# A change to a kernel

A Trainium2 kernel in raw Bass. Each change is traced through the code before it is run; then its result is given, and at the end why.

## The inputs

From the reference program:

~~~python
kernel_name = 'mk_cond_resid_d4_seqx_r8_055f47'
~~~

The reference program's inputs, by name, type and shape:

~~~text
x: float32 [8, 128, 512]
itok_B_2_6: int32 [8]
itok_B_1_7: int32 [8]
itok_B_0_23: int32 [8]
itok_Bx16_0_63: int32 [8, 16]
itok_B_207_1644: int32 [8]
L0_cond_W_gate: float32 [1376, 512]
L0_cond_W_up: float32 [1376, 512]
L0_cond_W_down: float32 [512, 1376]
L0_cond_A_gate: float32 [1, 16, 16, 512]
L0_cond_B_gate: float32 [1, 16, 1376, 16]
L0_cond_A_up: float32 [1, 16, 16, 512]
L0_cond_B_up: float32 [1, 16, 1376, 16]
L0_cond_A_down: float32 [1, 16, 16, 1376]
L0_cond_B_down: float32 [1, 16, 512, 16]
L1_cond_weight: float32 [512, 512]
L1_cond_bias: float32 [512]
L1_cond_lora_a_weights: float32 [8, 16, 512]
L1_cond_lora_b_weights: float32 [8, 512, 16]
L1_cond_scaling_factors: float32 [8]
L2_cond_W: float32 [512, 512]
L2_cond_b: float32 [512]
L2_cond_lora_As: float32 [32, 512, 16]
L2_cond_lora_Bs: float32 [32, 16, 512]
L3_cond_Wq: float32 [4096, 512]
L3_cond_Wk: float32 [1024, 512]
L3_cond_Wv: float32 [1024, 512]
L3_cond_Wo: float32 [512, 4096]
L3_cond_q_norm_w: float32 [128]
L3_cond_k_norm_w: float32 [128]
L3_cond_k_cache: float32 [64, 32, 8, 128]
L3_cond_v_cache: float32 [64, 32, 8, 128]
~~~

## The kernel

This version passes the check below. Parts that the changes do not touch are left out, as marked.

~~~python
from contextlib import ExitStack
import numpy as np
import concourse.bass as bass
from concourse import mybir
F32 = mybir.dt.float32
F32R = mybir.dt.float32r
I32 = mybir.dt.int32
ALU = mybir.AluOpType
ACT = mybir.ActivationFunctionType
AX = mybir.AxisListType
P = 128
B, S, H = 8, 128, 512
# ... lines 13 to 15 left out
FT = -(-F // P)
# ... lines 17 to 23 left out
D, HQ, HK = 128, 32, 8
REP = HQ // HK
PAGES, PSIZE, NPP = 64, 32, 16
L = NPP * PSIZE
LT = L // P
NK = L + S
JT = NK // P
G = 2
NPAIR = HK // G
HP = G * REP
NH = HP + G
# ... lines 35 to 37 left out
NEG = -1e30
TWO_PI = 2.0 * np.pi
FIRST = 1
ROUND = 1.5 * 2.0 ** 23
class Count:
    def __init__(self, sem, base=0):
        self.sem, self.base, self.n = sem, base, 0
# ... lines 45 to 47 left out
    def value(self, back=0):
        return self.base + (self.n - back)
def build_program(nc, a):
# ... lines 51 to 54 left out
    with ctx:
        def sem(name):
            return ctx.enter_context(nc.semaphore(name))
# ... lines 58 to 88 left out
        seq_f = tensor(ctx, "seq_f", [P, B])
# ... lines 90 to 141 left out
        w_raw3 = arena[:, 0:HP * H].rearrange("p (t h) -> p t h", t=HP)
        wkv_raw = arena[:, HP * H:(HP + 2 * G) * H].rearrange("p (t h) -> p t h", t=2 * G)
        pr_flat = arena[:, (HP + 2 * G) * H:(HP + 2 * G) * H + HP * NK]
        pr = pr_flat.rearrange("p (h k) -> p h k", h=HP)
# ... lines 146 to 194 left out
        def in_steps(eng, uses, step, prepare, use, between=None):
# ... lines 196 to 198 left out
            with eng.Fori(0, NLOOP) as i:
                uses.loop = [i * n for n in step]
# ... lines 201 to 204 left out
            uses.n = [n + (NLOOP - 1) * m for n, m in zip(uses.n, step)]
# ... lines 206 to 214 left out
        def tile(t, j):
            return t[:, j] if isinstance(j, int) else t[:, bass.ds(j, 1)].rearrange("p o n -> p (o n)")
# ... lines 217 to 225 left out
        gate_up_jobs = [j for i, t in enumerate((bgT, buT)) for j in spread((s_perm, i + 1), bgu_perm[i], FPART, FSUB, t[:, :])]
# ... lines 227 to 230 left out
        for i, t in enumerate((bdT, b1T)):
            late_jobs += spread((s_permo, i + 1), bo_perm[i], P, OSUB, t[:, :])
        def copy_jobs(eng, copy, which, uses, jobs):
            for i, (_, pieces, n, cols, dst) in enumerate(jobs):
                v = uses.take(i % 2)
                if i % 2 == which:
                    eng.wait_ge(m_full[which], v)
                    src = bank[which][0:n, 0:len(pieces) * P].rearrange("p (t c) -> p t c", c=P)
                    copy(dst, src[:, :, 0:cols]).then_inc(m_free[which], 1)
        def w12_dst(w, t):
            return w[:, :, :, t * P:(t + 1) * P]
        def gate_tile(name, j):
            return a[name][j * P:j * P + rows(j), :] if isinstance(j, int) else a[name][bass.ds(j * P, P), :]
        def down_tile(j):
            w = a["L0_cond_W_down"]
            return (w[:, j * P:j * P + rows(j)] if isinstance(j, int) else w[:, bass.ds(j * P, P)]).rearrange("(t p) f -> p t f", p=P)
        def load_gate_up(eng, j, buf):
            n = rows(j)
            for w, name in enumerate(("L0_cond_W_gate", "L0_cond_W_up")):
# ... lines 250 to 255 left out
        with nc.Block() as block:
            @block.sync
            def _(sp):
# ... lines 259 to 270 left out
                for c in range(2):
                    sp.wait_ge(s_xl, 2 * 2 * KT + (c + 1) * KT)
                    for i in range(c * BLK, (c + 1) * BLK):
                        for part in range(2):
                            sp.dma_start(x_scratch[i].rearrange("p (i k c) -> p i k c", i=2, k=KT)[:, part],
                                         xh[:, part, :, i * S:(i + 1) * S].bitcast(F32)).then_inc(s_xs, 16)
# ... lines 277 to 283 left out
            def _(pool):
# ... lines 285 to 291 left out
                nc.gpsimd.affine_select(hot16[:, :], hot16[:, :], [[-R, B]], ALU.is_ge, 0.0, base=0,
                                        channel_multiplier=1).then_inc(s_const, 1)
                nc.gpsimd.affine_select(hot32[:, :], hot32[:, :], [[-PSIZE, P // PSIZE]], ALU.is_ge, 0.0, base=0,
                                        channel_multiplier=1).then_inc(s_const, 1)
                pool.wait_ge(s_const, 7)
                nc.gpsimd.affine_select(hot16[:, :], hot16[:, :], [[R, B]], ALU.is_ge, 0.0, base=R - 1,
                                        channel_multiplier=-1).then_inc(s_const, 1)
                nc.gpsimd.affine_select(hot32[:, :], hot32[:, :], [[PSIZE, P // PSIZE]], ALU.is_ge, 0.0, base=PSIZE - 1,
                                        channel_multiplier=-1).then_inc(s_const, 1)
                def gather(dst, index, src, done):
                    nc.gpsimd.indirect_dma_start(
                        dst, None, src, bass.IndirectOffsetOnAxis(ap=index, axis=0)).then_inc(done, 16)
# ... lines 304 to 306 left out
                for i, name in enumerate(("L0_cond_B_gate", "L0_cond_B_up")):
# ... lines 308 to 315 left out
                for i, (index, src) in enumerate(((row_d, a["L0_cond_B_down"].rearrange("l a (p j) r -> (l a p) (j r)", j=OSUB)),
# ... lines 317 to 330 left out
            def _(pe):
# ... lines 332 to 336 left out
                def fill(i, pieces, n, cols):
                    begin(i)
                    for c, piece in enumerate(pieces):
# ... lines 340 to 343 left out
                def jobs_of(jobs):
                    for i, (wait, pieces, n, cols, _) in enumerate(jobs):
# ... lines 346 to 365 left out
                for c in range(2):
                    for i, w in enumerate((agT, auT)):
# ... lines 368 to 376 left out
                def gate_use(j, buf):
# ... lines 378 to 382 left out
                    for c in range(2):
                        if not isinstance(j, int) or j:
                            pe.wait_ge(s_act, j * 2 + (c - 1))
                        for w, t in enumerate((tg, tu)):
# ... lines 387 to 396 left out
                for c in range(2):
# ... lines 398 to 401 left out
                    def down_use(j, buf):
                        n = rows(j)
                        first, end = (isinstance(j, int) and j == e for e in (0, FT - 1))
                        pe.wait_ge(m_free[buf], uses.value(buf))
                        pe.wait_ge(s_al, j + (c * FT + 1))
                        ins = nc.tensor.matmul(tail[c][:, :], ad_ring[0:n, buf, :], tile(act, j)[0:n, half(c)], start=first, stop=end)
                        if end:
                            ins.then_inc(s_tf, 1)
                        for h in range(KT):
                            last = both_parts(quarter(h), lambda i: wdT[0:n, buf, i, h * P:(h + 1) * P], lambda i: act_hl[0:n, buf, i, :], first)
# ... lines 412 to 426 left out
                for n, (aT, w, bT, t) in enumerate(((lambda k: a1T[:, k, :], w1T, b1T, tu),
# ... lines 428 to 451 left out
            def _(act_e):
                ac = nc.scalar
                uses = Uses()
                for i, n in enumerate(("itok_B_2_6", "itok_B_1_7", "itok_B_0_23")):
# ... lines 456 to 461 left out
                def high(i, dst, src):
                    act_e.wait_ge(m_full[i], uses.take(i))
                    uses.take(2)
                    ac.copy(dst, src).then_inc(s_hi, 1)
                for c in range(2):
                    for k in range(KT):
                        act_e.wait_ge(m_full[k % 2], uses.take(k % 2))
                        ac.copy(xT[:, k, half(c)], bank[k % 2][:, :])
                        ac.copy(xh[:, 0, k, half(c)], bank[k % 2][:, :]).then_inc(m_free[k % 2], 1)
                copy_jobs(act_e, ac.copy, 0, uses, early_jobs)
                copy_jobs(act_e, ac.copy, 0, uses, gate_up_jobs)
                for i in range(2):
                    act_e.wait_ge(m_free[i], uses.value(i))
                def gate_prepare(j, buf):
# ... lines 476 to 480 left out
                    for w, t in enumerate((bgT, buT)):
                        cols = t[:, j * P:j * P + n] if isinstance(j, int) else t[:, bass.ds(j * P, P)]
                        last = ac.copy(b_ring[:, buf, w, 0:n], cols)
                    last.then_inc(s_ring, 1)
                def gate_use(j, buf):
                    n = rows(j)
                    for c in range(2):
                        act_e.wait_ge(s_gu, j * 2 + (c + 1))
                        ac.activation(silu[0:n, c, :], wide[c][0:n, 0:TB], ACT.Silu).then_inc(s_si, 1)
                in_steps(act_e, uses, GATE_STEP, gate_prepare, gate_use, lambda: copy_jobs(act_e, ac.copy, 0, uses, late_jobs))
# ... lines 491 to 496 left out
                def updated(n, c):
                    for h in range(KT):
                        act_e.wait_ge(s_x1, 2 * KT * n + KT * c + h + 1)
                        ac.copy(xh[:, 0, h, half(c)], xT[:, h, half(c)]).then_inc(s_xh, 1)
                for c in range(2):
                    def down_prepare(j, buf):
# ... lines 503 to 505 left out
                        ac.copy(ad_ring[0:n, buf, :], tile(adT, j)[0:n, :])
                        ac.copy(act_hl[0:n, buf, 0, :], tile(act, j)[0:n, half(c)]).then_inc(s_ah, 1)
# ... lines 508 to 510 left out
                        elif c == 0:
# ... lines 512 to 520 left out
                for i in range(2):
                    last = ac.activation(trig_out[:, i, :, :], trig_in[:, i, :, :], ACT.Sin)
# ... lines 523 to 526 left out
                for i in range(B):
                    v = uses.take(i % 2)
                    if i % 2 == 0:
                        act_e.wait_ge(m_full[0], v)
                        ac.copy(x_tok[:, i, :], bank[0][:, :]).then_inc(m_free[0], 1)
            @block.vector
            def _(dve):
                step = Count(s_dve)
                uses = Uses()
                def then(ins):
                    step.inc(ins)
                    dve.wait_ge(s_dve, step.value())
# ... lines 539 to 544 left out
                for i in range(3):
                    last = v.tensor_tensor(own[:, i, :], adapters[:, i, :], hot16[:, :], ALU.mult)
                then(last)
                then(v.tensor_reduce(own1[:, 0:3], own[:, :, :], AX.X, ALU.add))
                v.tensor_copy(own_slot[:, :], own1[:, 1:2])
                for i in range(3):
                    v.scalar_tensor_tensor(row_r[:, i:i + 1], own1[:, i:i + 1], float(R), lane16[:, :], ALU.mult, ALU.add)
                v.tensor_scalar(row_f[:, :], adapters[:, 0, :], float(FPART), lane_f[:, 0:1], ALU.mult, ALU.add)
                v.tensor_scalar(row_d[:, :], adapters[:, 0, :], float(P), lane_f[:, 0:1], ALU.mult, ALU.add)
                v.tensor_scalar(row_o[:, :], adapters[:, 1, :], float(P), lane_f[:, 0:1], ALU.mult, ALU.add)
                for k in range(KT):
                    v.tensor_scalar(row_i[:, :, k], adapters[:, 2, :], float(H), float(k * P), ALU.mult, ALU.add)
                for g in range(P // PSIZE):
                    last = v.tensor_scalar(picked[:, :, g], table[:, :, :, g].rearrange("p b t -> p (b t)"),
                                           hot32[:, g:g + 1], None, ALU.mult)
                then(last)
                then(v.tensor_reduce(kv_f[:, :], picked[:, :, :], AX.X, ALU.add))
                v.tensor_scalar(kv_f[:, :], kv_f[:, :], float(PSIZE), None, ALU.mult)
                then(v.tensor_copy(own1[:, 3:4], lane32[:, :]))
                v.tensor_scalar(row_kv[:, :], kv_f[:, :], own1[:, 3:4], float(NPAIR), ALU.add, ALU.mult)
                then(v.tensor_scalar(row_i[:, :, :], row_i[:, :, :], lane_f[:, 0:1], None, ALU.add))
                v.tensor_scalar(mask0[:, :], hot16[:, :], SCALE0, None, ALU.mult)
                v.tensor_scalar(mask2[:, :], hot16[:, :], SCALE2, None, ALU.mult).then_inc(s_rows, 1)
# ... lines 568 to 577 left out
                def mask_rows(dst, t, c, mask):
                    masks.n += 1
                    dve.wait_ge(s_tf, masks.value())
                    v.tensor_tensor(dst[:, half(c)].rearrange("p (b c) -> p b c", b=BLK), tail[t][:, :].rearrange("p (b c) -> p b c", b=BLK),
                                    mask[:, c * BLK:(c + 1) * BLK].rearrange("p (b o) -> p b o", o=1).to_broadcast([P, BLK, S]),
                                    ALU.mult).then_inc(s_mask, 1)
                order(0)
                for c in range(2):
                    for i, t in enumerate((tg, tu)):
# ... lines 587 to 597 left out
                def gate_use(j, buf):
                    n = rows(j)
                    for c in range(2):
                        dve.wait_ge(s_si, j * 2 + (c + 1))
                        v.tensor_tensor(tile(act, j)[0:n, half(c)], silu[0:n, c, :], wide[c][0:n, TB:2 * TB], ALU.mult).then_inc(s_act, 1)
                in_steps(dve, uses, GATE_STEP, gate_prepare, gate_use, lambda: copy_jobs(dve, v.tensor_copy, 1, uses, late_jobs))
                dve.wait_ge(s_scale, 16)
                then(v.tensor_scalar(mask1[:, :], hot16[:, :], scale1[:, 0:1], None, ALU.mult))
# ... lines 606 to 608 left out
                def update(n, c, bias):
                    dve.wait_ge(s_grp, 2 * KT * n + KT * c + KT)
                    for h in range(KT):
                        if bias is None:
                            ins = v.tensor_tensor(xT[:, h, half(c)], quarter(h), xT[:, h, half(c)], ALU.add)
                        else:
                            ins = v.scalar_tensor_tensor(xT[:, h, half(c)], quarter(h), bias[:, h:h + 1], xT[:, h, half(c)], ALU.add, ALU.add)
# ... lines 616 to 637 left out
                v.tensor_copy(seq_f[:, :], seqlens[:, :])
                then(v.tensor_scalar(pos[:, :], seqlens[:, :], lane_f[:, 0:1], None, ALU.add))
                angle, turned = trig_out[:, 0, :, :], trig_out[:, 1, :, :]
                for b in range(B):
                    last = v.tensor_scalar(angle[:, b, :], freq[:, :], pos[:, b:b + 1], None, ALU.mult)
                then(last)
# ... lines 644 to 646 left out
                for i, shift in ((0, 0.0), (1, 0.25)):
                    red = trig_in[:, i, :, :]
                    then(v.tensor_scalar(turned, angle, 1.0 / TWO_PI, shift, ALU.mult, ALU.add))
                    then(v.tensor_scalar(turned, turned, ROUND, ROUND, ALU.add, ALU.subtract))
                    then(v.scalar_tensor_tensor(red, turned, -float(c1), angle, ALU.mult, ALU.add))
                    then(v.scalar_tensor_tensor(red, turned, -float(c2), red, ALU.mult, ALU.add))
                    then(v.scalar_tensor_tensor(red, turned, -float(c3), red, ALU.mult, ALU.add))
                    then(v.tensor_scalar(red, red, shift * TWO_PI, 3.1415925, ALU.add, ALU.min))
                    then(v.tensor_scalar(red, red, -3.1415925, None, ALU.max))
                v.tensor_scalar(turned[:, 0, 0:1], pos[:, 0:1], 0.0, None, ALU.mult).then_inc(s_trig, 1)
# ... lines 657 to 666 left out
                for i in range(2):
                    w1 = normw[:, i:i + 1, 0:hd].to_broadcast([P, B, hd])
                    w2 = normw[:, i:i + 1, hd:D].to_broadcast([P, B, hd])
                    v.tensor_tensor(rope_all[:, :, i, 0, 0:hd], cos, w1, ALU.mult)
                    v.tensor_tensor(rope_all[:, :, i, 0, hd:D], cos, w2, ALU.mult)
                    v.scalar_tensor_tensor(rope_all[:, :, i, 1, 0:hd], sin, -1.0, w2, ALU.mult, ALU.mult)
                    last = v.tensor_tensor(rope_all[:, :, i, 1, hd:D], sin, w1, ALU.mult)
# ... lines 674 to 684 left out
        build_attention(nc, a, ctx, tensor, sem, bank, wide, tail, ident, seq_f, row_kv, prime, w_raw3, wkv_raw, pr, s_w, s_ropest, x_scratch, rope_scratch, out)
def load_projections(nc, a, pair, w_raw, wkv_raw, loaded):
    rows = HP * D
    nc.gpsimd.dma_start(w_raw, a["L3_cond_Wq"][bass.ds(pair * rows, rows)].rearrange("(t p) h -> p t h", p=P)).then_inc(loaded, 16)
    for i, w in enumerate(("L3_cond_Wk", "L3_cond_Wv")):
        nc.gpsimd.dma_start(wkv_raw[:, i * G:(i + 1) * G, :],
                            a[w][bass.ds(pair * (G * D), G * D)].rearrange("(t p) h -> p t h", p=P)).then_inc(loaded, 16)
def build_attention(nc, a, ctx, tensor, sem, bank, wide, tail, ident, seq_f, row_kv, prime, w_raw3, wkv_raw, pr, s_w, s_ropest, x_scratch, rope_scratch, out):
    QW = HP * D
# ... lines 694 to 697 left out
    woT = tensor(ctx, "woT", [P, 2, HP, H], F32R)
# ... lines 699 to 705 left out
    rb = tensor(ctx, "rb", [P, REP + G, D])
    qT = tensor(ctx, "qT", [P, G, REP * S], F32R)
    kT = tensor(ctx, "kT", [P, G, NK], F32R)
    prT = tensor(ctx, "prT", [P, 2, JT, REP * S], F32R)
    oT = tensor(ctx, "oT", [P, 2, G, REP * S], F32R)
# ... lines 711 to 714 left out
    bias = tensor(ctx, "bias", [P, NK])
# ... lines 716 to 719 left out
    mx = tensor(ctx, "mx", [P, HP])
    nm = tensor(ctx, "nm", [P, HP])
    den = tensor(ctx, "den", [P, HP])
    rden = tensor(ctx, "rden", [P, HP])
# ... lines 724 to 731 left out
    s_rowskv = sem("pair_rows_ready")
    s_carry = sem("pool_waits_carried")
    s_keyno = sem("key_numbers_made")
    s_step = sem("dve_step3")
    s_wo = sem("out_weights_loaded")
    s_wohi = sem("out_weights_high_part_ready")
    s_whi = sem("weights_high_part_ready")
    s_vnew = sem("new_values_copied")
    s_vhi = sem("values_high_part_ready")
    s_vs = sem("values_split")
    s_phi = sem("probs_high_part_ready")
    s_kc = sem("new_keys_copied")
    s_q0 = sem("first_queries_copied")
    s_q1 = sem("second_queries_copied")
    s_rope = sem("rotated")
    s_sfull = sem("scores_full")
    s_sfree = sem("scores_masked")
# ... lines 749 to 755 stand in the diff
    s_yadd = sem("out_share_added")
    s_out = sem("out_share_stored")
    s_added = sem("last_shares_added")
    s_ohi = sem("values_high_part_copied")
    t_full = [sem(f"probs_transposed{i}") for i in range(2)]
    t_free = [sem(f"probs_copied{i}") for i in range(2)]
    j_full = sem("new_probs_transposed")
    j_free = sem("new_probs_copied")
    c_full = [sem(f"chunk_full{i}") for i in range(2)]
    c_free = [sem(f"chunk_free{i}") for i in range(2)]
    NWJ = HP + 2 * G
    WC = NWJ // 2
    WO = HP // 2
    FRONT, BACK = (4, 4), (1, 0)
    TURN = [FRONT[i] + BACK[i] for i in range(2)]
    PRE = [WC + WO + FRONT[i] for i in range(2)]
    PAIRC = [WC + WO + B * TURN[i] for i in range(2)]
    def weight_jobs():
        for t in range(HP):
# ... lines 775 to 783 left out
    def turns(eng, turn):
        turn(0, 0, [WC, WC], True, False, "out", False, True)
        with eng.Fori(0, NPAIR - 1) as pair:
            with eng.Fori(0, B - 2) as last:
                turn(pair, last + 1, [pair * PAIRC[i] + last * TURN[i] + PRE[i] for i in range(2)], True, True, None, True, True)
            turn(pair, B - 1, [pair * PAIRC[i] + ((B - 2) * TURN[i] + PRE[i]) for i in range(2)], True, True, "next", True, False)
            turn(pair + 1, 0, [pair * PAIRC[i] + ((B - 1) * TURN[i] + PRE[i] + WC) for i in range(2)], True, True, "out", False, True)
        pair = NPAIR - 1
        with eng.Fori(0, B - 2) as last:
            turn(pair, last + 1, [last * TURN[i] + (pair * PAIRC[i] + PRE[i]) for i in range(2)], True, True, None, True, True)
        turn(pair, B - 1, [pair * PAIRC[i] + (B - 2) * TURN[i] + PRE[i] for i in range(2)], True, True, None, True, False)
        turn(NPAIR, 0, [pair * PAIRC[i] + (B - 1) * TURN[i] + PRE[i] for i in range(2)], False, True, None, False, False)
    def head(h):
        i = h if h < REP else h + G
        return slice(i, i + 1)
    def chunks(extra, h):
        if extra == "next":
            return [(i, job) for i, job in enumerate(weight_jobs()) if i * HP // NWJ == h]
        return [(h, out_job(h))] if extra == "out" else []
    with nc.Block() as block:
# ... lines 804 to 810 stand in the diff
            nc.gpsimd.memset(tick[:, 1:3], 0.0).then_inc(s_keyno, 1)
            pool.wait_ge(s_keyno, 2)
            NCARRY = 1 + 6 * B
            def carry(n):
                pool.wait_ge(s_carry, n + FIRST)
                nc.gpsimd.tensor_tensor(tick[:, 2:3], tick[:, 1:2], tick[:, 1:2], ALU.add).then_inc(s_carry, 1)
            def loads(pair, b, n):
                u = unit(pair, b)
                pool.wait_ge(s_rowskv, pair + FIRST)
                pool.wait_ge(s_sfull, u * HP + 1)
                pool.wait_ge(s_vs, u + FIRST)
                carry(n)
                nc.gpsimd.tensor_copy(rows_now[:, :], row_kv[:, bass.ds(b * LT, LT)]).then_inc(s_rowsnow, 1)
                pool.wait_ge(s_rowsnow, u + 1)
                carry(n + 1)
                pool.wait_ge(s_ropest, 16)
                nc.gpsimd.dma_start(rope[:, :, :].rearrange("p i d -> p (i d)"),
                                    rope_scratch[bass.ds(b, 1)].rearrange("o p n -> (o p) n")).then_inc(s_ropel, 16)
                for t in range(LT):
                    nc.gpsimd.indirect_dma_start(k_raw[:, t, :], None, k_rows,
                                                 bass.IndirectOffsetOnAxis(ap=rows_now[:, t:t + 1], axis=0)).then_inc(s_k, 16)
                for t in range(LT):
                    nc.gpsimd.indirect_dma_start(v_raw[:, t, :], None, v_rows,
                                                 bass.IndirectOffsetOnAxis(ap=rows_now[:, t:t + 1], axis=0)).then_inc(s_v, 16)
            def load_x(b):
                nc.gpsimd.dma_start(xTb[:, :, :, :].rearrange("p i k c -> p (i k c)"),
                                    x_scratch[bass.ds(b, 1)].rearrange("o p n -> (o p) n")).then_inc(s_xt, 16)
            def add_share(u, b, n):
                pool.wait_ge(s_yadd, u + 1 + FIRST)
                carry(n)
                nc.gpsimd.dma_start(out[bass.ds(b, 1)].rearrange("o p h -> (o p) h"), y[:, :], accum_op=ALU.add).then_inc(s_out, 16)
            def split_values(pair, b, n, then_x, shared=True):
# ... lines 843 to 845 left out
                pool.wait_ge(s_sfree, u * HP + FIRST)
                carry(n)
                nc.gpsimd.iota(bias[:, 0:L], [[1, L]], base=0, channel_multiplier=0,
                               allow_small_or_imprecise_dtypes=True).then_inc(s_keyno, 1)
                if then_x is not None:
# ... lines 851 to 853 left out
                pool.wait_ge(s_pv, u * G + FIRST)
                pool.wait_ge(s_vnew, u + 1)
                pool.wait_ge(s_v, u * (16 * LT) + 16 * LT)
                carry(n + (1 if then_x is None else 2))
# ... lines 858 to 860 left out
            def load_output(pair, n):
                pool.wait_ge(s_whi, pair * NWJ + HP)
                carry(n)
                nc.gpsimd.dma_start(wo_raw, a["L3_cond_Wo"][:, bass.ds(pair * QW, QW)].rearrange("(t p) e -> p t e", p=P)).then_inc(s_wo, 16)
            def turn(pair, b, n, share, then_x, then_load=None):
# ... lines 866 to 868 left out
                if share is not None:
# ... lines 870 to 888 left out
                add_share(unit(pair + 1, 0) - 2, B - 2, m + 3)
                split_values(pair + 1, 0, m + 4, 1)
                turn(pair + 1, 1, m + 7, B - 1, 2)
            pair = NPAIR - 1
            with pool.Fori(0, B - 3) as b:
                turn(pair, b + 2, b * 6 + (pair * NCARRY + START), b, b + 3)
            turn(pair, B - 1, pair * NCARRY + (START + 6 * (B - 3)), B - 3, None)
            n = pair * NCARRY + (START + 6 * (B - 2) - 1)
            for i in (2, 1):
                add_share(NPAIR * B - i, B - i, n + 2 - i)
                pool.wait_ge(s_out, 16 * (NPAIR * B - i + 1))
                nc.gpsimd.memset(tick[:, 3:4], 0.0).then_inc(s_added, 1)
        @block.tensor
        def _(pe):
            def turn(pair, b, before, front, back, extra, projected, ahead):
                n, u = unit(pair, b), unit(pair, b - 1)
                full = [Count(c, before[i]) for i, c in enumerate(c_full)]
                def begin(i):
# ... lines 907 to 912 stand in the diff
                    for step in range(first, first + count):
                        k, (x_part, w_part) = step // 3, PASSES[step % 3]
                        last = nc.tensor.matmul(bank[i][:, :], xTb[:, x_part, k, :], w[:, w_part, k, :],
                                                start=(step == 0), stop=(step == NPROD - 1))
# ... lines 917 to 928 stand in the diff
                        last = nc.tensor.transpose(bank[i][:, c * P:(c + 1) * P], piece, ident[:, :])
                    full[i].inc(last)
# ... lines 931 to 937 stand in the diff
                    last.then_inc(t_full[w], 1)
                def sums(g, j):
                    for v_part, p_part in ((0, 0), (0, 1), (1, 0)):
                        last = nc.tensor.matmul(tail[g][:, :], vt[:, v_part, j, g * D:(g + 1) * D], prT[:, p_part, j, :],
                                                start=(j == 0 and v_part + p_part == 0), stop=(j == JT - 1 and v_part == 1))
                    return last
                def values(g, w):
                    pe.wait_ge(t_free[w], u * G + g + 1 + FIRST)
                    for j in (2 * w, 2 * w + 1):
                        sums(g, j)
                def values_new(g):
                    if g == 0:
                        pe.wait_ge(j_free, u + 1)
                    else:
                        begin(0)
                    sums(g, JT - 1).then_inc(s_pv, 1)
                def score(h):
                    if h < 2:
                        pe.wait_ge(t_free[h], n * G + FIRST)
                        pe.wait_ge(s_sfree, n * HP + FIRST)
                    else:
                        pe.wait_ge(s_sfree, n * HP + (h - 1) + FIRST)
                    g, i = h // REP, h % REP
# ... lines 961 to 967 left out
                if projected:
                    for i in range(2):
                        full[i].n += 1
                elif front:
                    begin(0)
                    begin(1)
                    pe.wait_ge(s_xt, n * 16 + 16)
                    for i, w in first_two:
                        project(i, w)
                if back:
                    pe.wait_ge(s_sfree, u * HP + HP + FIRST)
                    probs_wide(0, 0)
                    probs_wide(0, 1)
                    pe.wait_ge(s_o, u * G + FIRST)
                    for c, piece in enumerate(probs_of(0, JT - 1)):
                        last = nc.tensor.transpose(tail[1][:, c * P:(c + 1) * P], piece, ident[:, :])
                    last.then_inc(j_full, 1)
                if front:
                    project(0, wqT[:, :, :, REP * D:QW])
                if back:
                    pe.wait_ge(s_yadd, u + FIRST)
# ... lines 989 to 996 stand in the diff
                    pe.wait_ge(s_k, n * (16 * LT) + 16 * LT)
                    transposes(1, [k_raw[:, t, 0:D] for t in range(LT)])
                if back:
                    values(1, 0)
                    values(1, 1)
                    values_new(1)
                if front:
                    transposes(0, [k_raw[:, t, D:2 * D] for t in range(LT)])
                def output(h0, m):
                    for h in range(h0, h0 + m):
                        if h % REP == 0:
                            pe.wait_ge(s_o, u * G + h // REP + 1 + FIRST)
                        for o_part, w_part in ((0, 0), (0, 1), (1, 0)):
                            last = nc.tensor.matmul(tail[0][:, :], oT[:, o_part, h // REP, (h % REP) * S:(h % REP + 1) * S], woT[:, w_part, h, :],
                                                    start=(h == 0 and o_part + w_part == 0), stop=(h == HP - 1 and o_part == 1))
                    return last
                if back:
                    output(0, REP)
                if front:
                    pe.wait_ge(s_rope, n * G + 1 + FIRST)
                    transposes(1, [ra[:, i, :] for i in range(REP)])
                if back:
                    output(REP, REP).then_inc(s_y, 1)
                if front:
                    transposes(0, [ra[:, REP + i, :] for i in range(G)])
                    pe.wait_ge(s_rope, n * G + 2 + FIRST)
                    transposes(1, [ra[:, REP + G + i, :] for i in range(REP)])
                    rotated = full[1].value()
                    begin(0)
                    for h in range(HP):
                        if h == REP:
                            pe.wait_ge(c_free[1], rotated + FIRST)
                        score(h)
                        for i, (pieces, _) in chunks(extra, h):
                            if i == 0:
# ... lines 1032 to 1041 stand in the diff
                pe.wait_ge(c_free[i % 2], full[i % 2].value() + FIRST)
                for c, piece in enumerate(pieces):
                    last = nc.tensor.transpose(bank[i % 2][:, c * P:(c + 1) * P], piece, ident[:, :])
                full[i % 2].inc(last)
            turns(pe, turn)
        @block.scalar
        def _(act):
            ac = nc.scalar
            def high_weights(count, src, i, dst, done):
                act.wait_ge(c_full[i], count)
                ac.copy(dst[:, 0], src[:, :].rearrange("p (t c) -> p t c", t=KT)).then_inc(done, 1)
            def turn(pair, b, before, front, back, extra, projected, ahead):
                n, u = unit(pair, b), unit(pair, b - 1)
                full0 = Count(c_full[0], before[0])
                def arrive():
                    full0.n += 1
                    act.wait_ge(c_full[0], full0.value())
                def squares(i, h0, m):
                    for h in range(m):
                        head = bank[i][:, h * D:(h + 1) * D]
                        last = ac.activation(head, head, ACT.Square, accum_out=ss[:, h0 + h:h0 + h + 1])
                    last.then_inc(c_free[i], 1)
                def high(bank_no, nth, dst, src):
                    act.wait_ge(c_full[bank_no], before[bank_no] + nth)
                    ac.copy(dst, src).then_inc(s_high, 1)
                def high_probs(g, w):
                    act.wait_ge(t_full[w], u * G + g + 1)
                    ac.copy(prT[:, 0, 2 * w:2 * w + 2, :], wide[w][:, :].rearrange("p (j c) -> p j c", j=2)).then_inc(s_phi, 1)
                def copy_values(g):
                    act.wait_ge(s_pv, u * G + g + 1 + FIRST)
                    ac.copy(oT[:, 0, g, :], tail[g][:, :]).then_inc(s_ohi, 1)
                def exponential(h):
                    act.wait_ge(s_nm, n * HP + h + 1)
# ... lines 1075 to 1083 stand in the diff
                    act.wait_ge(s_rope, n * G + FIRST)
# ... lines 1085 to 1090 stand in the diff
                    act.wait_ge(j_full, u + 1)
                    ac.copy(prT[:, 0, JT - 1, :], tail[1][:, :]).then_inc(s_phi, 1)
                    for h in range(HP - 2, HP):
                        normalise(u, h)
                if front:
                    act.wait_ge(s_q0, n + 1)
                    squares(1, 0, REP)
                    arrive()
                    ac.copy(qk[:, REP + G:NH, :], bank[0][:, :].rearrange("p (h d) -> p h d", d=D)).then_inc(s_q1, 1)
                    act.wait_ge(s_q1, n + 1)
                    squares(0, REP + G, REP)
                if back:
                    high_probs(1, 0)
                    high_probs(1, 1)
                    arrive()
                    ac.copy(prT[:, 0, JT - 1, :], bank[0][:, :]).then_inc(s_phi, 1)
                    copy_values(0)
                own = BACK[0] if back else 0
                if front:
                    high(1, 2, kT[:, 0, 0:L], bank[1][:, :])
                if back:
                    copy_values(1)
                if front:
                    high(0, 3 + own, kT[:, 1, 0:L], bank[0][:, :])
                    high(1, 3, qT[:, 0, :], bank[1][:, :])
                    high(0, 4 + own, kT[:, :, L:NK], bank[0][:, 0:G * S].rearrange("p (g c) -> p g c", g=G))
                    high(1, 4, qT[:, 1, :], bank[1][:, :])
                if back:
                    act.wait_ge(*((s_keyno, n + 3) if front else (s_added, 1)))
                    act.wait_ge(s_y, u + 1)
                    ac.copy(y[:, :], tail[0][:, :]).then_inc(s_yadd, 1)
                if front:
                    for h in range(HP):
                        for i, (_, dst) in chunks(extra, h):
# ... lines 1125 to 1132 stand in the diff
        @block.vector
# ... lines 1134 to 1140 stand in the diff
                                ALU.subtract).then_inc(c_free[i % 2], 1)
            def turn(pair, b, before, front, back, extra, projected, ahead):
                n, u = unit(pair, b), unit(pair, b - 1)
                full1 = Count(c_full[1], before[1])
                at = Count(s_step, n * NSTEP)
                def then(ins):
                    at.inc(ins)
                    dve.wait_ge(s_step, at.value())
                def arrive():
                    full1.n += 1
                    dve.wait_ge(c_full[1], full1.value())
                def root():
                    dve.wait_ge(c_free[0], before[0] + 2 + FIRST)
                    x_, y_, t_ = var[:, :], rs[:, :], nt[:, :]
                    then(v.tensor_scalar(x_, ss[:, :], 1.0 / D, EPS, ALU.mult, ALU.add))
                    then(v.tensor_scalar(y_.bitcast(I32), x_.bitcast(I32), -0.5, float(0x5F3759DF), ALU.mult, ALU.add))
                    for _ in range(3):
                        then(v.tensor_tensor(t_, y_, y_, ALU.mult))
                        then(v.scalar_tensor_tensor(t_, t_, -0.5, x_, ALU.mult, ALU.mult))
                        then(v.scalar_tensor_tensor(y_, t_, 1.5, y_, ALU.add, ALU.mult))
                    v.tensor_scalar(q_scale[:, 0, :], y_, SCALE, None, ALU.mult)
                    then(v.tensor_scalar(q_scale[:, 1, :], y_, -SCALE, None, ALU.mult))
                def rotate(h0, m0, kinds):
                    for k0, m, kind in kinds:
                        q, o, s = qk[:, k0:k0 + m, :], ra[:, k0:k0 + m, :], rb[:, k0 - h0:k0 - h0 + m, :]
                        cos_w, sin_w = (rope[:, 2 * kind + i:2 * kind + i + 1, :] for i in range(2))
                        v.tensor_tensor(o, q, cos_w.to_broadcast([P, m, D]), ALU.mult)
                        v.tensor_tensor(s[:, :, 0:half], q[:, :, half:D], sin_w[:, :, 0:half].to_broadcast([P, m, half]), ALU.mult)
                        last = v.tensor_tensor(s[:, :, half:D], q[:, :, 0:half], sin_w[:, :, half:D].to_broadcast([P, m, half]), ALU.mult)
                    then(last)
# ... lines 1171 to 1173 left out
                    v.tensor_tensor(prT[:, 1, 2 * w:2 * w + 2, :], wide[w][:, :].rearrange("p (j c) -> p j c", j=2),
                                    prT[:, 0, 2 * w:2 * w + 2, :], ALU.subtract).then_inc(t_free[w], 1)
                def low_new(g):
                    dve.wait_ge(s_phi, u * 6 + 3 * g + 3)
                    src, done = (bank[0], c_free[0]) if g else (tail[1], j_free)
                    v.tensor_tensor(prT[:, 1, JT - 1, :], src[:, :], prT[:, 0, JT - 1, :], ALU.subtract).then_inc(done, 1)
                def halves(t):
                    return t.rearrange("p (c k) -> p c k", c=2)
                def low(nth, i, dst, src, high_part):
                    dve.wait_ge(s_high, n * 5 + nth)
                    v.tensor_tensor(dst, src, high_part, ALU.subtract).then_inc(c_free[i], 1)
                def mask_max(h):
                    dve.wait_ge(s_sfull, n * HP + h + 1 + HP)
                    v.memset(tick[:, 0:1], 0.0)
                    scores = wide[h % 2][:, :].rearrange("p (c k) -> p c k", c=2)[:, :, 0:NK // 2]
                    v.tensor_tensor_reduce(halves(pr[:, h, :]), scores, halves(bias[:, :]), 1.0, -3.0e38, ALU.add, ALU.max,
                                           mx[:, h:h + 1]).then_inc(s_sfree, 1)
                    dve.wait_ge(s_sfree, n * HP + h + 1 + FIRST)
# ... lines 1192 to 1198 stand in the diff
                if front:
                    arrive()
                    v.tensor_copy(qk[:, 0:REP, :], bank[1][:, :].rearrange("p (h d) -> p h d", d=D)).then_inc(s_q0, 1)
                if back:
                    low_probs(0, 0)
                    low_probs(0, 1)
                    low_new(0)
                if front:
                    dve.wait_ge(s_ropel, n * 16 + 16)
# ... lines 1208 to 1213 stand in the diff
                    low_new(1)
                    low_values(0)
                if front:
                    root()
                    keys = ra[:, REP:REP + G, :]
                    v.tensor_tensor(keys, keys, rs[:, REP:REP + G].rearrange("p (h o) -> p h o", o=1).to_broadcast([P, G, D]), ALU.mult).then_inc(s_rope, 1)
                if back:
                    low_values(1)
# ... lines 1222 to 1229 stand in the diff
                    low(5, 1, qT_low[:, 1, :], bank[1][:, :], qT[:, 1, :])
                if extra == "next":
# ... lines 1232 to 1238 stand in the diff
                            if extra == "next":
                                low_weights(s_whi, pair * NWJ + (NWJ + i + 1), i, dst)
                            else:
                                low_weights(s_wohi, pair * HP + (i + 1), i, dst)
                        if h >= 2:
                            reciprocal(h - 2)
                    reciprocal(HP - 2)
                    reciprocal(HP - 1)
                    assert at.n == NSTEP, at.n
            for i, (_, dst) in enumerate(weight_jobs()):
                low_weights(s_whi, i + 1, i, dst)
            turns(dve, turn)
_NAMES = ["x", "itok_B_2_6", "itok_B_1_7", "itok_B_0_23", "itok_Bx16_0_63", "itok_B_207_1644",
          "L0_cond_W_gate", "L0_cond_W_up", "L0_cond_W_down", "L0_cond_A_gate", "L0_cond_B_gate", "L0_cond_A_up",
          "L0_cond_B_up", "L0_cond_A_down", "L0_cond_B_down", "L1_cond_weight", "L1_cond_bias", "L1_cond_lora_a_weights",
          "L1_cond_lora_b_weights", "L1_cond_scaling_factors", "L2_cond_W", "L2_cond_b", "L2_cond_lora_As",
          "L2_cond_lora_Bs", "L3_cond_Wq", "L3_cond_Wk", "L3_cond_Wv", "L3_cond_Wo", "L3_cond_q_norm_w",
# ... lines 1256 to 1267 left out
~~~

## The check

Each version is built for the chip and then run in the instruction-level simulator with its race detector on. The run must end, and the outputs must be finite and agree with the reference within bounds. A version can fail by a data race, a semaphore race, a deadlock, NaN or inf, wrong values, a read of memory that it has not written, or a refusal by the build. The simulator fills memory that was never written with NaN and refuses most reads of bytes that still belong to an earlier tile.

## Change 1, to the kernel above

~~~diff
--- before.py
+++ after.py
@@ -749,7 +749,7 @@
     s_nm = sem("negative_max_ready")
     s_exp = sem("exp_done")
     s_rden = sem("denominator_ready")
-    s_p = sem("probs_ready")
+    s_p = [sem(f"probs_ready{i}") for i in range(G)]
     s_pv = sem("values_summed")
     s_o = sem("values_copied")
     s_y = sem("out_share_full")
@@ -804,7 +804,7 @@
         @block.gpsimd
         def _(pool):
             for i, primed in enumerate((s_rowskv, s_vs, s_pv, s_carry, c_free[0], c_free[1], t_free[0], t_free[1],
-                                        s_sfree, s_o, s_yadd, s_rope, s_p)):
+                                        s_sfree, s_o, s_yadd, s_rope, s_p[0], s_p[1])):
                 nc.gpsimd.memset(prime[:, i:i + 1], 0.0).then_inc(primed, FIRST)
             nc.gpsimd.memset(prime[:, 15:16], 0.0).then_inc(s_sfull, HP)
             nc.gpsimd.memset(bias[:, L:NK], 0.0).then_inc(s_keyno, 1)
@@ -907,6 +907,7 @@
                     pe.wait_ge(c_free[i], full[i].value() + FIRST)
                 PASSES = ((0, 0), (0, 1), (1, 0))
                 NPROD = KT * len(PASSES)
+                AHEAD = [0] + [1 + 3 * h for h in range(HP - 1)] + [2 * NPROD]
                 def project(i, w, first=0, count=NPROD):
                     if first == 0:
                         begin(i)
@@ -917,12 +918,14 @@
                     if first + count == NPROD:
                         full[i].inc(last)
                 first_two = ((0, wkvT), (1, wqT[:, :, :, 0:REP * D]))
-                def project_ahead(part, parts):
-                    count = 2 * NPROD // parts
-                    which, first = divmod(part * count, NPROD)
-                    if part == 0:
+                def project_ahead(first, end):
+                    if first == 0:
                         pe.wait_ge(s_xt, n * 16 + 32)
-                    project(*first_two[which], first, count)
+                    while first < end:
+                        which, step = divmod(first, NPROD)
+                        count = min(end - first, NPROD - step)
+                        project(*first_two[which], step, count)
+                        first += count
                 def transposes(i, pieces):
                     begin(i)
                     for c, piece in enumerate(pieces):
@@ -931,7 +934,7 @@
                 def probs_of(g, j):
                     return [pr[:, g * REP + i, j * P:(j + 1) * P] for i in range(REP)]
                 def probs_wide(g, w):
-                    pe.wait_ge(s_p, u * HP + (g + 1) * REP + FIRST)
+                    pe.wait_ge(s_p[g], u * REP + REP + FIRST)
                     pe.wait_ge(t_free[w], u * G + g + FIRST)
                     for c, piece in enumerate(probs_of(g, 2 * w) + probs_of(g, 2 * w + 1)):
                         last = nc.tensor.transpose(wide[w][:, c * P:(c + 1) * P], piece, ident[:, :])
@@ -989,8 +992,8 @@
                     pe.wait_ge(s_vs, u + 1 + FIRST)
                     values(0, 0)
                     values(0, 1)
+                    probs_wide(1, 0)
                     values_new(0)
-                    probs_wide(1, 0)
                     probs_wide(1, 1)
                     transposes(0, probs_of(1, JT - 1))
                 if front:
@@ -1032,10 +1035,9 @@
                                 pe.wait_ge(*((s_w, pair * 48 + 96) if extra == "next" else (s_wo, pair * 16 + 16)))
                             transposes(i % 2, pieces)
                         if ahead and extra is None:
-                            project_ahead(h, HP)
+                            project_ahead(AHEAD[h], AHEAD[h + 1])
                     if ahead and extra == "out":
-                        for i, (to, w) in enumerate(first_two):
-                            project_ahead(i, 2)
+                        project_ahead(0, 2 * NPROD)
             full = [Count(c) for c in c_full]
             pe.wait_ge(s_w, 48)
             for i, (pieces, _) in enumerate(weight_jobs()):
@@ -1075,9 +1077,9 @@
                     ac.activation(pr[:, h, :], pr[:, h, :], ACT.Exp, bias=nm[:, h:h + 1], scale=q_scale[:, 0, head(h)],
                                   accum_out=den[:, h:h + 1]).then_inc(s_exp, 1)
                 def normalise(of, h):
-                    act.wait_ge(s_rden, of * HP + h + 1)
-                    ac.activation(pr[:, h, :], pr[:, h, :], ACT.Copy, scale=rden[:, h:h + 1]).then_inc(s_p, 1)
-                if front:
+                    act.wait_ge(s_rden, of * REP + h - REP + 1)
+                    ac.activation(pr[:, h, :], pr[:, h, :], ACT.Copy, scale=rden[:, h:h + 1]).then_inc(s_p[1], 1)
+                def new_keys_values(n):
                     arrive()
                     act.wait_ge(s_vs, n + FIRST)
                     ac.copy(v_raw[:, LT, :], bank[0][:, G * D:2 * G * D]).then_inc(s_vnew, 1)
@@ -1085,6 +1087,10 @@
                     ac.copy(qk[:, REP:REP + G, :], bank[0][:, 0:G * D].rearrange("p (h d) -> p h d", d=D)).then_inc(s_kc, 1)
                     act.wait_ge(s_kc, n + 1)
                     squares(0, REP, G)
+                if projected:
+                    full0.n += 1
+                elif front:
+                    new_keys_values(n)
                 if back:
                     high_probs(0, 0)
                     high_probs(0, 1)
@@ -1125,8 +1131,11 @@
                             done = TURN if back else FRONT
                             high_weights(before[i % 2] + (done[i % 2] + i // 2 + 1), bank[i % 2], i % 2, dst, s_whi if extra == "next" else s_wohi)
                         exponential(h)
-                        if h >= 2:
+                        if h >= REP + 2:
                             normalise(n, h - 2)
+                        if ahead and h == (REP + 1 if extra is None else HP - 1):
+                            full0.n = (TURN if back else FRONT)[0] + (WO if extra else 0)
+                            new_keys_values(n + 1)
             for i, (_, dst) in enumerate(weight_jobs()):
                 high_weights(i // 2 + 1, bank[i % 2], i % 2, dst, s_whi)
             turns(act, turn)
@@ -1134,7 +1143,7 @@
         def _(dve):
             v = nc.vector
             half = D // 2
-            NSTEP = 16
+            NSTEP = 20
             def low_weights(ready, count, i, dst):
                 dve.wait_ge(ready, count)
                 v.tensor_tensor(dst[:, 1], bank[i % 2][:, :].rearrange("p (t c) -> p t c", t=KT), dst[:, 0],
@@ -1192,7 +1201,12 @@
                     v.tensor_scalar(nm[:, h:h + 1], mx[:, h:h + 1], q_scale[:, 1, head(h)], None, ALU.mult).then_inc(s_nm, 1)
                 def reciprocal(h):
                     dve.wait_ge(s_exp, n * HP + h + 1)
-                    v.reciprocal(rden[:, h:h + 1], den[:, h:h + 1]).then_inc(s_rden, 1)
+                    last = v.reciprocal(rden[:, h:h + 1], den[:, h:h + 1])
+                    if h < REP:
+                        then(last)
+                        v.tensor_scalar(pr[:, h, :], pr[:, h, :], rden[:, h:h + 1], None, ALU.mult).then_inc(s_p[0], 1)
+                    else:
+                        last.then_inc(s_rden, 1)
                 def low_values(g):
                     dve.wait_ge(s_ohi, u * G + g + 1)
                     v.tensor_tensor(oT[:, 1, g, :], tail[g][:, :], oT[:, 0, g, :], ALU.subtract).then_inc(s_o, 1)
@@ -1208,6 +1222,8 @@
                     dve.wait_ge(s_kc, n + 1)
                     dve.wait_ge(s_q0, n + 1)
                     then(rotate(0, REP + G, ((0, REP, 0), (REP, G, 1))))
+                    dve.wait_ge(s_keyno, n + 3)
+                    then(v.tensor_scalar(bias[:, 0:L], bias[:, 0:L], seq_f[:, bass.ds(b, 1)], NEG, ALU.is_ge, ALU.mult))
                 if back:
                     low_probs(1, 0)
                     low_probs(1, 1)
@@ -1222,8 +1238,6 @@
                 if front:
                     low(1, 1, kT_low[:, 0, 0:L], bank[1][:, :], kT[:, 0, 0:L])
                     low(2, 0, kT_low[:, 1, 0:L], bank[0][:, :], kT[:, 1, 0:L])
-                    dve.wait_ge(s_keyno, n + 3)
-                    then(v.tensor_scalar(bias[:, 0:L], bias[:, 0:L], seq_f[:, bass.ds(b, 1)], NEG, ALU.is_ge, ALU.mult))
                     rotate(REP + G, REP, ((REP + G, REP, 0),)).then_inc(s_rope, 1)
                     low(3, 1, qT_low[:, 0, :], bank[1][:, :], qT[:, 0, :])
                     low(4, 0, kT_low[:, :, L:NK], bank[0][:, 0:G * S].rearrange("p (g c) -> p g c", g=G), kT[:, :, L:NK])
@@ -1232,7 +1246,7 @@
                     dve.wait_ge(s_v, (pair + 1) * (B * 16 * LT))
                     v.tensor_scalar(row_kv[:, :], row_kv[:, :], 1.0, None, ALU.add).then_inc(s_rowskv, 1)
                 if front:
-                    dve.wait_ge(s_p, n * HP + FIRST)
+                    dve.wait_ge(s_p[1], n * REP + FIRST)
                     for h in range(HP):
                         mask_max(h)
                         for i, (_, dst) in chunks(extra, h):
~~~

### Trace

1. Hunks in order.
 - `s_p` becomes two semaphores, one per key group.
 - The prime list grows from 13 to 14 entries (columns 0 to 13 of `prime`).
 - `AHEAD` is a new table, and `project_ahead` takes a step range.
 - `probs_wide` waits on `s_p[g]`.
 - `probs_wide(1, 0)` moves before `values_new(0)`.
 - ScalarE `normalise` now covers heads 4 to 7 only, and the counts of `s_rden` change.
 - `new_keys_values` is a function, and turns with `ahead` call it for `n + 1`. It touches bank 0, `v_raw[:, LT]`, `qk`, `ss`, `s_vnew`, `s_kc`, `c_free[0]`.
 - `NSTEP` becomes 20.
 - `reciprocal` scales heads 0 to 3 on VectorE.
 - The `bias` step moves earlier.
 - The wait before `mask_max` uses `s_p[1]`.

2. Constants: REP=4, G=2, HP=8, KT=4, NPROD=12, JT=5, B=8, NPAIR=4, TURN[0]=5, FRONT[0]=4, WO=4. Primes: column 13 is new and column 15 is used for `s_sfull`, so the columns do not meet. Both halves of `s_p` get FIRST=1.

3. Does `AHEAD` cover every step once? It is [0,1,4,7,10,13,16,19,24], nine entries, so `AHEAD[h + 1]` exists at h=7. h=0 does step 0, with `begin(0)`. h=4 does 10 to 13, split into 10-11 on bank 0 (which incs `full[0]`) and step 0 on bank 1, with `begin(1)`. h=7 does 19 to 24 and ends bank 1. `start` is true only at step 0 of each bank. `project_ahead(0, 24)` does both banks whole. The bank 1 wait is met, since `pe.wait_ge(c_free[1], rotated + FIRST)` precedes `score(4)`. The interleaved scores go to `wide`, other banks, so no accumulation bits are cleared across groups.

4. Are the `s_p` counts right? PE asks `u * REP + REP + FIRST`, 5 for unit 0: prime plus four. VectorE gives four to `s_p[0]` per unit, from `reciprocal(0..3)`. ScalarE gives four to `s_p[1]`: heads 4 and 5 at h=6 and 7, heads 6 and 7 in the next turn's `range(HP - 2, HP)`. `s_rden` then counts four per unit: head 4 asks `of*4 + 1`, head 7 `of*4 + 4`. For unit 31 the ask on `s_p` is 129, which is the final total. The counts agree.

5. Does VectorE scale `pr` safely? `dve.wait_ge(s_exp, n * HP + h + 1)` covers ScalarE's Exp write and `den`. The pointer scalar `rden` is read straight after being written, the case for which the Trainium skill's VectorE page demands a semaphore; `then(last)` is that wait. The operands are SBUF with a [P,1] scalar, in place on identical addresses, so the two-port mode's half split does not overlap elsewhere. `rden` columns 0 to 3 now have VectorE alone as user.

6. `NSTEP`: `assert at.n == NSTEP`. `root` has 2 + 9 + 1 = 12, the two `rotate` calls have one inner `then` each, the first call one outer, `bias` one: 16. Four reciprocals make 20. The move of `bias` adds none. The base `n * NSTEP` keeps step.

7. Could `mask_max` of unit n overwrite `pr` or `nm` still in use? Heads 4 to 7 are last written by ScalarE, covered by `s_p[1]` at `n * REP + FIRST`. Heads 0 to 3 are written by VectorE itself, and its own later waits on `s_sfree` in the previous unit's `mask_max(6)` and `mask_max(7)` cover those writes. PE reads of the old probabilities precede the scores in PE order, and the TensorE page says matmuls complete in program order; `s_sfull` is therefore enough. The old `nm` reads ended before `s_exp`, which the reciprocals of the previous unit waited for.

8. Moved transposes: `probs_wide(1, 0)` waits `t_free[0]` at `u*2 + 2`, already asked by `values(0, 0)`. It writes `wide[0]`, not `tail`. ScalarE's `high_probs(1, 0)` then overwrites `prT[:, 0, 0:2]`; PE's readers of that block, `values(0, 0)`, precede the transposes. `values_new(0)` reads block 4, which ScalarE rewrites only after `transposes(0, probs_of(1, JT - 1))`, still later on PE. Its new wait on `s_p[1]` needs `normalise(u, 6)` and `(u, 7)`, which follow only `j_full`, set by PE earlier. `values_new(0)` needs `j_free` from `low_new(0)`, independent of this. No cycle closes.

9. Early `new_keys_values(n + 1)`: is the awaited `c_full[0]` count right? First turn: before=WC, `full0.n` = 4 + 4, then `arrive` asks WC+9; the next turn starts at PRE = WC+4+4, so +1 agrees. A middle turn with extra None asks before+6, next before is +5. Turn (pair+1, 0) has back and "out": 5 + 4 + 1, and the next base is PAIRC+PRE: 2WC + 2·4 + 40 + 4 against 2WC + 4 + 39 + 5 + 4, equal. Inside the pair loop, turn B-1 has `ahead` False and the following turn has `projected` False, so the call falls at the start there. A projected turn skips one with `full0.n += 1`, after which its arrivals are numbers 2 and 3 as before.

10. Does it overwrite anything live in turn n? `v_raw[:, LT]` waits `s_vs` at `n + 1 + FIRST`, that is, unit n's split is done. `qk[:, REP:REP+G]` was read by the first `rotate`, and `ss` by `root`; the printed wait `s_rope` with the argument `n + 1` asks both rotations of unit n, later than each. In bank 0 the projection started only after `begin(0)`, so VectorE's `low(4, ...)` or `low_weights` reads had released it. `squares` releases the bank once, as before.

11. Can ScalarE hang there? With extra None it stops at h=5, after `exponential(5)`. The projection ends in PE's h=4 pass, which needs scores up to 4 and hence `mask_max(3)`; none waits for exponential 6. `s_vs` for unit n needs `s_pv` at `n * G + FIRST` and `s_vnew` at `n + 1`, both from turn n's earlier part or before, and the value DMAs. Pool's lines 851 to 853 and 858 to 860 are left out; PE at h=0 already awaited `s_xt` at `n*16 + 32`, so Pool is past the `load_x` there. With "out", ScalarE calls at h=7 after the last `high_weights`, so VectorE can free bank 0 and 1 for PE's `begin`. `reciprocal(6)` and `(7)` wait on Exp only.

12. Could the earlier `s_keyno` wait starve? `n + 3` is two memsets plus iota n+1. That iota follows `add_share` of unit n-2, whose `s_yadd` comes in turn n-1, and `s_sfree` at `n * HP + FIRST`. The printed ScalarE line `act.wait_ge(*((s_keyno, n + 3) ...` before its own `s_yadd` shows iota n cannot need this turn's share. What VectorE does later in turn n, such as `low_probs(1, 0)`, feeds only `s_pv` and `s_y`, which iota n does not await. `then` orders `bias` before `mask_max`.

13. Weighing: no count, order or operand failed. The riskiest access is ScalarE's early write of unit n+1's values into `v_raw[:, LT]`, closed by `act.wait_ge(s_vs, n + FIRST)` called with `n + 1`. The remaining doubt lies in Pool's left-out lines. The forecast is that this version will pass.

Verdict before the run: it passes the check (chance of passing: 87 in 100).

### Result

The version passed the check.

## Why change 1 passed

A near version deadlocked:

~~~text
DeadlockException: Deadlock detected!
simulate(): machine quiescent with 30 timeline(s) still parked — deadlock:
  core 0 I-2816: parked on SemWait { wait: SyncWait { sync_type: semaphore, id: 172, ant_name: Some("second_queries_copied"), wait_mode: sem_ge_imm, wait_value: Some(2), wait_reg: None }, receive_overhead_ns: 8 }
  core 0 I-3845: parked on SemWait { wait: SyncWait { sync_type: semaphore, id: 196, ant_name: Some("chunk_free0"), wait_mode: sem_ge_reg, wait_value: None, wait_reg: Some("PE_tmp_3842") }, receive_overhead_ns: 29 }
[cut]
~~~

From that version to this one:

~~~diff
--- before.py
+++ after.py
@@ -1135,5 +1135,5 @@
                             normalise(n, h - 2)
                         if ahead and h == (REP + 1 if extra is None else HP - 1):
-                            full0.n = before[0] + (TURN if back else FRONT)[0] + (WO if extra else 0)
+                            full0.n = (TURN if back else FRONT)[0] + (WO if extra else 0)
                             new_keys_values(n + 1)
             for i, (_, dst) in enumerate(weight_jobs()):
~~~

The likeliest break was the early `new_keys_values(n + 1)` on ScalarE: its `arrive()` must ask for exactly the projection that TensorE runs ahead into bank 0. `Count.value` returns `self.base + (self.n - back)`, and `full0 = Count(c_full[0], before[0])` already holds the base. `full0.n = (TURN if back else FRONT)[0] + (WO if extra else 0)` must therefore be relative.

In the first turn `before[0]` is WC = 6, so n = 4 + 4 = 8. After `arrive()` the wait is 6 + 9 = 15, the count that the ahead projection brings.

The near version added `before[0]` again: n = 14, and the wait is 6 + 15 = 21. The count stops at 15, since TensorE's next `begin(0)` needs the `c_free[0]` that `squares(0, REP, G)` gives only after that wait. That fits the message: `chunk_free0` is parked in a register wait, likely TensorE's. `second_queries_copied` is parked at 2, unit 1's count, which ScalarE never reaches; the waiter is likely Pool, in its left-out lines 851 to 853 before `load_x`, since VectorE in that turn stops no later than `dve.wait_ge(s_kc, n + 1)`.

The deciding rule, that a Count's n is relative to its base, comes from the code. The near version on a chip: not run.

The trace in hindsight. The forecast was right; step 9 decided it, with "`arrive` asks WC+9", which recounts to 15 and is the very count the near version broke.

Step 11 is false in "hence `mask_max(3)`": `score(4)` waits `n * HP + 3 + FIRST`, three masks of unit n, so `mask_max(2)`. Step 8 is false in "which follow only `j_full`": `normalise` also waits `s_rden`, and `high_probs` before it waits `t_full`. Step 12 is false in "feeds only `s_pv` and `s_y`": `low_probs` increments `t_free[w]`, and the chain runs on to `s_o` and `s_yadd`. None of the three alters its conclusion.

Steps 11 and 12 leaned on Pool's left-out lines; the pass settles that doubt for the simulator.

To carry over. When a wait is moved into an earlier turn and its counter is set by assignment, check whether the counter object already adds the base, and recount the awaited value against the next turn's base for the first, a middle and the pair-crossing turn.
